# A change to a kernel

A Trainium2 kernel in Tile for eight cores. Each change is traced through the code before it is run; then its result is given, and at the end why.

## The inputs

From the reference program:

~~~python
kernel_name = 'mk_sandwich_d1_jaxref_r8_d1d55c'
~~~

The reference program's inputs, by name, type and shape, before any split over the cores:

~~~text
L0_attn_x: bfloat16 [4, 1024, 128]
L0_attn_W_dq: bfloat16 [128, 32]
L0_attn_W_uq: bfloat16 [32, 128]
L0_attn_W_dkv: bfloat16 [128, 32]
L0_attn_W_uk: bfloat16 [32, 128]
L0_attn_W_uv: bfloat16 [32, 128]
L0_attn_W_o: bfloat16 [128, 128]
L0_ffn_wqkv: bfloat16 [2, 128, 1536]
L0_ffn_q_scale: bfloat16 [2, 64]
L0_ffn_k_scale: bfloat16 [2, 64]
L0_ffn_wo: bfloat16 [2, 512, 128]
L0_ffn_ln_g: bfloat16 [2, 128]
L0_ffn_ln_b: bfloat16 [2, 128]
L0_ffn_w1: bfloat16 [2, 128, 682]
L0_ffn_b1: bfloat16 [2, 682]
L0_ffn_w2: bfloat16 [2, 341, 128]
L0_ffn_b2: bfloat16 [2, 128]
~~~

## The kernel

This version passes the check below.

~~~python
import ml_dtypes
import numpy as np
import concourse.bass as bass
from concourse import mybir
BF = mybir.dt.bfloat16
F32 = mybir.dt.float32
ACT = mybir.ActivationFunctionType
ALU = mybir.AluOpType
S = 1024
T = 580
BASE1 = 448
NEG = -1e30
CHUNKS = [(0, 256), (256, 324)]
def input_shard_spec():
    return {
        "L0_attn_x": (("core_a", "core_b"), None, None),
        "L0_attn_W_uq": (None, "hbm"),
        "L0_attn_W_uk": (None, "hbm"),
        "L0_attn_W_uv": (None, "hbm"),
    }
def _tables():
    D = 64
    half_idx = np.arange(0, D, 2, dtype=np.float64)
    inv = 1.0 / 10000.0 ** (half_idx / D)
    base = (half_idx + 0.4 * D) / (1.4 * D)
    out = np.zeros((2, 4, 128, T), np.float64)
    for h in range(2):
        t = np.arange(T) + h * BASE1
        f = inv[:, None] * t[None, :]
        power = (t - 512) / 32.0
        sc = base[:, None] ** power[None, :]
        c, s = np.cos(f), np.sin(f)
        cq = np.concatenate([c * sc, c * sc], 0)
        sq = np.concatenate([-s * sc, s * sc], 0)
        ck = np.concatenate([c / sc, c / sc], 0)
        sk = np.concatenate([-s / sc, s / sc], 0)
        for i, a in enumerate((cq, sq, ck, sk)):
            out[h, i] = np.concatenate([a, a], 0)
    return out.astype(ml_dtypes.bfloat16)
def _consts():
    ident = np.eye(128)
    r = np.arange(64)[:, None]
    q = np.arange(64)[None, :]
    cur = np.where(q >= r, 0.0, NEG)
    prev = np.where(r >= q, 0.0, NEG)
    none = np.full((64, 64), NEG)
    ev, od, ev0 = np.concatenate([cur, prev]), np.concatenate([prev, cur]), np.concatenate([cur, none])
    rep = lambda m: np.tile(m[:, None, :], (1, 4, 1)).reshape(128, 256)
    mask = np.concatenate([rep(ev), rep(od)], 1)
    mask0 = np.concatenate([rep(ev0), rep(od)], 1)
    k = np.arange(128)[:, None]
    tri = np.where(k <= np.arange(128)[None, :], 0.0, NEG)
    sel16 = np.zeros((128, 8, 16))
    for t in range(8):
        sel16[:64, t, 2 * t] = 1
        sel16[64:, t, 2 * t + 1] = 1
    etop = np.zeros((128, 128))
    etop[:64, :64] = np.eye(64)
    ebot = ident - etop
    onesp = np.zeros((128, 4, 32))
    for a in range(4):
        onesp[:, a, 8 * a:8 * a + 8] = 1
    c = np.concatenate([ident, tri, onesp.reshape(128, 128), np.zeros((128, 128)), etop, ebot, np.ones((128, 128)), sel16.reshape(128, 128), mask, mask0], 1)
    selb = np.zeros((16, 8, 128))
    for t in range(8):
        selb[2 * t, t, :64] = 1
        selb[2 * t + 1, t, 64:] = 1
    return c.astype(ml_dtypes.bfloat16), selb.reshape(16, 1024).astype(ml_dtypes.bfloat16)
def kernel(tc, ins, outs):
    nc = tc.nc
    out = outs[0]
    g = {k.replace("L0_attn_", "a_").replace("L0_ffn_", "f_"): v for k, v in ins.items()}
    PE, DVE, AC, PL, SP = nc.tensor, nc.vector, nc.scalar, nc.gpsimd, nc.sync
    mm = PE.matmul
    pid = nc.partition_id()
    half = pid % 2
    tab_np = _tables()
    cst_np, selb_np = _consts()
    tab_d = nc.inline_tensor(tab_np, name="ropetab")
    cst_d = nc.inline_tensor(cst_np, name="cst")
    selb_d = nc.inline_tensor(selb_np, name="selbt")
    x = g["a_x"]
    BLK = [(b * 128, min(128, T - b * 128)) for b in range(5)]
    import contextlib
    st = contextlib.ExitStack()
    with st:
        cp = st.enter_context(tc.sbuf_pool(name="const", bufs=1))
        wk = st.enter_context(tc.sbuf_pool(name="work", bufs=3))
        sm = st.enter_context(tc.sbuf_pool(name="small", bufs=4))
        def ct(shape, name, dt=BF):
            return cp.tile(shape, dt, name=name)
        xall = ct([128, 8, 128], "xall")
        SP.dma_start(out=xall[:, 0:4, :], in_=x[0, 0:512, :].rearrange("(b p) c -> p b c", p=128))
        wd = ct([128, 64], "wd")
        AC.dma_start(out=wd[:, 0:32], in_=g["a_W_dq"][:, :])
        AC.dma_start(out=wd[:, 32:64], in_=g["a_W_dkv"][:, :])
        cst = ct([128, cst_np.shape[1]], "cst")
        SP.dma_start(out=cst[:, 0:512], in_=cst_d[:, 0:512])
        wu = ct([64, 64], "wu")
        AC.dma_start(out=wu[0:32, :], in_=g["a_W_uq"][:, :])
        AC.dma_start(out=wu[32:64, :], in_=g["a_W_uk"][:, :])
        wuv = ct([64, 64], "wuv")
        AC.dma_start(out=wuv[32:64, :], in_=g["a_W_uv"][:, :])
        SP.dma_start(out=xall[:, 4:8, :], in_=x[0, 512:1024, :].rearrange("(b p) c -> p b c", p=128))
        cs_ = lambda i: cst[:, 128 * i:128 * i + 128]
        ident, tri, zer, etop, ebot, ones = cs_(0), cs_(1), cs_(3), cs_(4), cs_(5), cs_(6)
        onesp = cs_(2).rearrange("p (t c) -> p t c", c=32)
        sel16 = cs_(7).rearrange("p (t c) -> p t c", c=16)
        maskA, mask0 = cst[:, 1024:1536], cst[:, 1536:2048]
        eps = ct([128, 1], "eps", F32)
        DVE.memset(eps[:], 1e-5)
        wup = ct([64, 2, 128], "wup")
        DVE.memset(wup[:], 0)
        VP = ct([128, 8, 8, 32], "VP")
        PL.memset(VP[:, 0:4], 0)
        PL.memset(VP[:, 4:8], 0)
        for p0 in (0, 32):
            w_ = wu[p0:p0 + 32, :].rearrange("p (a j d) -> p a j d", a=2, d=8)
            A_ = wup[p0:p0 + 32, 0, :].rearrange("p (j s) -> p j s", s=32)
            B_ = wup[p0:p0 + 32, 1, :].rearrange("p (j s) -> p j s", s=32)
            DVE.tensor_copy(out=A_[:, :, 0:8], in_=w_[:, 0, :, :])
            DVE.tensor_copy(out=B_[:, 2:4, 0:8], in_=w_[:, 1, 0:2, :])
            DVE.tensor_copy(out=B_[:, 0:2, 0:8], in_=w_[:, 1, 2:4, :])
        def rstd_of(mv, n, m=128):
            r = sm.tile([128, 8], F32, name="rstd")
            AC.activation(out=r[0:m, 0:n], in_=mv[0:m, 0:n, 1], func=ACT.Ln, bias=eps[0:m, :])
            AC.activation(out=r[0:m, 0:n], in_=r[0:m, 0:n], func=ACT.Exp, scale=-0.5)
            return r
        def stats(src, mv, i, m):
            bs = sm.tile([128, 6], F32, name="bnst")
            DVE.bn_stats(out=bs[0:m, :], in_=src)
            DVE.bn_aggr(out=mv[0:m, i, :], in_=bs[0:m, :])
        def lnorm_block(src, m, dst, mv, r, i):
            DVE.tensor_scalar(out=dst, in0=src, scalar1=mv[0:m, i, 0:1], scalar2=r[0:m, i:i + 1], op0=ALU.subtract, op1=ALU.mult)
        AC.preload_act_table_set("natural_log_exp_and_others")
        SL = 1028
        QT = ct([128, 2, S], "QT")
        KT = ct([128, 2, S], "KT")
        every = ct([64, 8, SL], "every")
        OT = ct([64, SL], "OT")
        xnT = ct([128, S], "xnT")
        cT = ct([64, S], "cT")
        DVE.memset(OT[:, S:SL], 0)
        def load_rest():
            L = {}
            L["xown"] = xown = ct([128, 5, 128], "xown")
            SP.dma_start(out=xown[:, 0:4, :], in_=x[0, bass.ds(half * BASE1, 512), :].rearrange("(b p) c -> p b c", p=128))
            SP.dma_start(out=xown[0:64, 4, :], in_=x[0, bass.ds(half * BASE1 + 512, 64), :])
            SP.dma_start(out=xown[64:68, 4, :], in_=x[0, 576:580, :])
            L["woa"] = woa = ct([64, 2, 128], "woa")
            SP.dma_start(out=woa[:], in_=g["a_W_o"][:, :].rearrange("(r p) c -> p r c", p=64))
            SP.dma_start(out=cst[:, 512:2048], in_=cst_d[:, 512:2048])
            L["selb"] = ct([16, 1024], "selb")
            SP.dma_start(out=L["selb"][:], in_=selb_d[:, :])
            qk4 = ct([4, 64], "qk4")
            SP.dma_start(out=qk4[0:2, :], in_=g["f_q_scale"][:, :])
            SP.dma_start(out=qk4[2:4, :], in_=g["f_k_scale"][:, :])
            vec6 = ct([6, 128], "vec6")
            SP.dma_start(out=vec6[0:2, :], in_=g["f_ln_g"][:, :])
            SP.dma_start(out=vec6[2:4, :], in_=g["f_ln_b"][:, :])
            SP.dma_start(out=vec6[4:6, :], in_=g["f_b2"][:, :])
            b1r = ct([2, 682], "b1r")
            SP.dma_start(out=b1r[:], in_=g["f_b1"][:, :])
            L["b2r"] = ct([1, 128], "b2r")
            SP.dma_start(out=L["b2r"][:], in_=g["f_b2"][1:2, :])
            tabs = ct([128, 4, T], "tabs")
            SP.dma_start(out=tabs[:], in_=tab_d[bass.ds(half, 1), :, :, :].rearrange("o k p t -> p (o k) t"))
            for nm, shp in (("wq", [128, 1536]), ("wsw", [128, 16, 2, 32]), ("wo", [128, 4, 128]), ("w1", [128, 682]), ("w2", [114, 3, 128])):
                L[nm] = [ct(shp, f"{nm}{l}") for l in range(2)]
            for l in range(2):
                SP.dma_start(out=L["wq"][l][:], in_=g["f_wqkv"][l, :, :])
                wv_ = L["wq"][l][:, 0:1024].rearrange("p (h two d) -> p h two d", two=2, d=32)
                PL.tensor_copy(out=L["wsw"][l][:, :, 0, :], in_=wv_[:, :, 1, :])
                PL.tensor_copy(out=L["wsw"][l][:, :, 1, :], in_=wv_[:, :, 0, :])
                SP.dma_start(out=L["wo"][l][:], in_=g["f_wo"][l, :, :].rearrange("(c p) n -> p c n", p=128))
                SP.dma_start(out=L["w1"][l][:], in_=g["f_w1"][l, :, :])
                SP.dma_start(out=L["w2"][l][0:114, 0:2, :], in_=g["f_w2"][l, 0:228, :].rearrange("(c p) n -> p c n", p=114))
                SP.dma_start(out=L["w2"][l][0:113, 2, :], in_=g["f_w2"][l, 228:341, :])
            svd = ct([4, 2, 2, 64], "svd")
            for r in range(2):
                DVE.tensor_copy(out=svd[:, 0, r, :], in_=qk4[:])
                DVE.tensor_copy(out=svd[:, 1, r, 0:32], in_=qk4[:, 32:64])
                DVE.tensor_copy(out=svd[:, 1, r, 32:64], in_=qk4[:, 0:32])
            vp = ps1.tile([128, 64], F32, name="od", bufs=2)
            mm(vp[:, 0:4], lhsT=svd[:, 0, :, :].rearrange("p r d -> p (r d)"), rhs=ident[0:4, 0:4], start=True, stop=True)
            mm(vp[:, 4:8], lhsT=svd[:, 1, :, :].rearrange("p r d -> p (r d)"), rhs=ident[0:4, 0:4], start=True, stop=True)
            mm(vp[:, 8:14], lhsT=vec6[:], rhs=ident[0:6, 0:6], start=True, stop=True)
            i = 14
            for h2 in range(2):
                for (o_, n_) in HC:
                    mm(vp[0:n_, i:i + 2], lhsT=b1r[:, 341 * h2 + o_:341 * h2 + o_ + n_], rhs=ident[0:2, 0:2], start=True, stop=True)
                    i += 2
            vt_ = ct([128, 32], "vecT", F32)
            DVE.tensor_copy(out=vt_[:, 0:14], in_=vp[:, 0:14])
            DVE.tensor_copy(out=vt_[0:113, 14:26], in_=vp[0:113, 14:26])
            DVE.tensor_copy(out=vt_[96:114, 14:18], in_=vp[96:114, 14:18])
            DVE.tensor_copy(out=vt_[96:114, 20:24], in_=vp[96:114, 20:24])
            L["col"] = lambda i: vt_[:, i:i + 1]
            L["tabl"] = [ct([128, 4, T], "tabl0"), tabs]
            for l in range(2):
                for i, c_ in enumerate((l, 4 + l, 2 + l, 6 + l)):
                    DVE.tensor_scalar(out=L["tabl"][l][:, i, :], in0=tabs[:, i, :], scalar1=vt_[:, c_:c_ + 1], scalar2=None, op0=ALU.mult)
            return L
        HC = [(0, 114), (114, 114), (228, 113)]
        cc_ctx = []
        with tc.psum_pool(name="ps1", bufs=1) as ps1:
            for hb in range(2):
                mv = sm.tile([128, 4, 2], F32, name="mv1")
                for b in range(4):
                    stats(xall[:, 4 * hb + b, :], mv, b, 128)
                r = rstd_of(mv, 4)
                tp = ps1.tile([128, 512], BF, name="od", bufs=2)
                for b in range(4):
                    xn = wk.tile([128, 128], BF, name="xn")
                    lnorm_block(xall[:, 4 * hb + b, :], 128, xn[:], mv, r, b)
                    PE.transpose(tp[:, 128 * b:128 * b + 128], xn[:], ident)
                cs = slice(512 * hb, 512 * hb + 512)
                DVE.tensor_copy(out=xnT[:, cs], in_=tp[:])
                cps = ps1.tile([64, 512], F32, name="od", bufs=2)
                mm(cps[:], lhsT=wd[:], rhs=xnT[:, cs], start=True, stop=True)
                DVE.tensor_copy(out=cT[:, cs], in_=cps[:])
                for ab in range(2):
                    for p0, dst in ((0, QT), (32, KT)):
                        pp = ps1.tile([128, 512], F32, name="od", bufs=2)
                        mm(pp[:], lhsT=wup[p0:p0 + 32, ab, :], rhs=cT[p0:p0 + 32, cs], start=True, stop=True)
                        if p0 == 0 or hb == 1:
                            DVE.tensor_copy(out=dst[:, ab, cs], in_=pp[:])
                        else:
                            AC.copy(out=dst[:, ab, cs], in_=pp[:])
                vp_ = ps1.tile([128, 4, 64], F32, name="od", bufs=2)
                for b in range(4):
                    mm(vp_[:, b, :], lhsT=cT[32:64, 512 * hb + 128 * b:512 * hb + 128 * b + 128], rhs=wuv[32:64, :], start=True, stop=True)
                for a in range(2):
                    for j in range(4):
                        DVE.tensor_copy(out=VP[:, 4 * hb:4 * hb + 4, 4 * a + j, 8 * j:8 * j + 8], in_=vp_[:, :, 32 * a + 8 * j:32 * a + 8 * j + 8])
            def attn1(qc):
                od = ps1.tile([128, 512], F32, name="od", bufs=2)
                nkb = 4 * (qc + 1)
                for kb in range(nkb):
                    q0 = max(0, 128 * kb - 512 * qc)
                    n = 512 - q0
                    diag = kb >= 4 * qc
                    for j in range(4):
                        sp = ps1.tile([128, 2, 512], F32, name="sp", bufs=3)
                        for ab, rt in ((0, j), (1, (j + 2) % 4)):
                            rr = slice(32 * rt, 32 * rt + 32)
                            mm(sp[:, ab, 0:n], lhsT=KT[rr, ab, 128 * kb:128 * kb + 128], rhs=QT[rr, ab, 512 * qc + q0:512 * qc + 512], start=True, stop=not diag, tile_position=(32 * rt, 0))
                        if diag:
                            for ab in range(2):
                                mm(sp[:, ab, 0:128], lhsT=ident, rhs=tri, start=False, stop=True)
                        pt = wk.tile([128, 2, 512], BF, name="pt", bufs=4)
                        AC.activation(out=pt[:, :, 0:n], in_=sp[:, :, 0:n], func=ACT.Exp, scale=float(1.0 / np.sqrt(8.0)))
                        fl = dict(start=(kb == 0 and j == 0), stop=(kb == nkb - 1 and j == 3))
                        mm(od[0:32, q0:512], lhsT=VP[:, kb, j, :], rhs=pt[:, 0, 0:n], tile_position=(0, 0), **fl)
                        mm(od[32:64, q0:512], lhsT=VP[:, kb, 4 + j, :], rhs=pt[:, 1, 0:n], tile_position=(0, 32), **fl)
                        mm(od[64:96, q0:512], lhsT=onesp[:, j, :], rhs=pt[:, 0, 0:n], tile_position=(0, 64), **fl)
                        mm(od[96:128, q0:512], lhsT=onesp[:, j, :], rhs=pt[:, 1, 0:n], tile_position=(0, 96), **fl)
                ld = wk.tile([64, 512], F32, name="ld", bufs=2)
                AC.activation(out=ld[:], in_=od[64:128, :], func=ACT.Ln)
                AC.activation(out=ld[:], in_=ld[:], func=ACT.Exp, scale=-1.0)
                DVE.tensor_tensor(out=OT[:, 512 * qc:512 * qc + 512], in0=od[0:64, :], in1=ld[:], op=ALU.mult)
            attn1(0)
            L = load_rest()
            attn1(1)
        with tc.collective(replica_groups=[list(range(8))], shared_outs=[every[:]], sems=2) as cc:
            i0 = cc.remote_dma_broadcast_einops(every[:, :, 0:512], OT[:, 0:512], remote_sem=cc.sems[0], repeat="R p f -> S p R f")
            i1 = cc.remote_dma_broadcast_einops(every[:, :, 512:SL], OT[:, 512:SL], remote_sem=cc.sems[1], repeat="R p f -> S p R f")
            cc.wait_inc(cc.sems[0], i0, acquire=[every[:, :, 0:512]])
            cc.wait_inc(cc.sems[1], i1, acquire=[every[:, :, 512:SL]])
        xown, woa, selb, b2r, col = L["xown"], L["woa"], L["selb"], L["b2r"], L["col"]
        wq, wsw, wo, w1, w2, tabl = (L[k] for k in ("wq", "wsw", "wo", "w1", "w2", "tabl"))
        lng = lambda l: col(8 + l)
        lnb = lambda l: col(10 + l)
        b2c = lambda l: col(12 + l)
        b1 = lambda l, i, n: col(14 + 2 * i + l)[0:n, :]
        ps = st.enter_context(tc.psum_pool(name="ps2", bufs=1))
        def pst(shape, dt=F32, name="mm", bufs=5):
            return ps.tile(shape, dt, name=name, bufs=bufs)
        XS = [ct([128, 64 + T + 2], f"XS{l}") for l in range(2)]
        kT = [ct([128, 4, 64 + T], f"kT{l}") for l in range(2)]
        qT = [ct([128, 4, T], f"qT{l}") for l in range(2)]
        VO = [ct([128, 5, 512], f"VO{l}") for l in range(2)]
        VE = [ct([128, 6, 512], f"VE{l}") for l in range(2)]
        OTn = [ct([128, 4, 1 + T], f"OTn{l}") for l in range(2)]
        hT2 = [ct([128, T], f"hT2{l}") for l in range(2)]
        uT = [ct([114, 3, T], f"uT{l}") for l in range(2)]
        z1 = ct([128, 5, 128], "z1", F32)
        for l in range(2):
            PL.memset(XS[l][:, 0:65], 0)
            PL.memset(XS[l][:, 64 + T:66 + T], 0)
            PL.memset(kT[l][:, :, 0:64], 0)
            PL.memset(OTn[l][:, :, 0:1], 0)
            PL.memset(VE[l][64:128, 0, :], 0)
        pp_ = PE.partition_id()
        ebase = (pp_ // 2) * (2 * SL) + (pp_ % 2) * BASE1
        evf = every[:].rearrange("p r f -> p (r f)")
        yA = pst([128, 4, 128])
        yB = pst([128, 128])
        ysl = lambda b: yA[:, b, :] if b < 4 else yB[:]
        mv2 = sm.tile([128, 5, 2], F32, name="mv2", bufs=2)
        DVE.memset(mv2[:], 1.0)
        mv3 = sm.tile([128, 5, 2], F32, name="mv2", bufs=2)
        DVE.memset(mv3[:], 1.0)
        for b, (ub, m) in enumerate(BLK):
            for r in range(2):
                mm(ysl(b)[0:m, :], lhsT=evf[:, bass.ds(ebase + r * SL + ub, m)], rhs=woa[:, r, :], start=(r == 0), stop=(r == 1))
            stats(ysl(b)[0:m, :], mv2, b, m)
        r2 = rstd_of(mv2, 5)
        for b, (ub, m) in enumerate(BLK):
            DVE.scalar_tensor_tensor(out=z1[0:m, b, :], in0=ysl(b)[0:m, :], scalar=r2[0:m, b:b + 1], in1=xown[0:m, b, :], op0=ALU.mult, op1=ALU.add)
            stats(z1[0:m, b, :], mv3, b, m)
        r3 = rstd_of(mv3, 5)
        mr = sm.tile([128, 5], F32, name="mr", bufs=1)
        DVE.tensor_tensor(out=mr[:], in0=mv2[:, :, 0], in1=r2[:, 0:5], op=ALU.mult)
        tpA = pst([128, 512], BF)
        tpB = pst([128, 128], BF)
        for b, (ub, m) in enumerate(BLK):
            hn = wk.tile([128, 128], BF, name="hn")
            lnorm_block(z1[0:m, b, :], m, hn[0:m, :], mv3, r3, b)
            PE.transpose(tpA[:, ub:ub + m] if b < 4 else tpB[:, 0:m], hn[0:m, :], ident[0:m, 0:m])
        for tp_, u0, n in ((tpA, 0, 256), (tpA, 256, 256), (tpB, 512, 68)):
            c0 = u0 % 512
            DVE.tensor_copy(out=XS[0][0:64, 64 + u0:64 + u0 + n], in_=tp_[0:64, c0:c0 + n])
            AC.copy(out=XS[0][64:128, 65 + u0:65 + u0 + n], in_=tp_[64:128, c0:c0 + n])
        x1 = ct([128, 5, 128], "x1", F32)
        for b, (ub, m) in enumerate(BLK):
            PL.tensor_scalar(out=x1[0:m, b, :], in0=z1[0:m, b, :], scalar1=mr[0:m, b:b + 1], scalar2=None, op0=ALU.subtract)
        res = ct([128, 5, 128], "res")
        PL.memset(res[:, 4, :], 0)
        def cblks(c):
            u0, n = CHUNKS[c]
            return [(b, ub, m) for b, (ub, m) in enumerate(BLK) if u0 <= ub < u0 + n]
        def stage_a(l, c):
            u0, n = CHUNKS[c]
            X = XS[l]
            hx = X[:, 64 + u0:64 + u0 + n]
            ss = pst([16, 512], name="ss", bufs=1)
            sums = []
            for t in range(8):
                A = pst([128, 512])
                mm(A[:, 0:n], lhsT=wq[l][:, 128 * t:128 * t + 128], rhs=hx, start=True, stop=True)
                B = pst([128, 512])
                mm(B[:, 0:n], lhsT=wsw[l][:, 2 * t:2 * t + 2, :, :].rearrange("p a b c -> p (a b c)"), rhs=hx, start=True, stop=True)
                sq = wk.tile([128, 324], BF, name="sq")
                AC.activation(out=sq[:, 0:n], in_=A[:, 0:n], func=ACT.Square)
                mm(ss[:, 0:n], lhsT=sel16[:, t, :], rhs=sq[:, 0:n], start=(t == 0), stop=(t == 7))
                i = 0 if t < 4 else 2
                a_ = wk.tile([128, 324], BF, name="ra")
                b_ = wk.tile([128, 324], BF, name="rb")
                DVE.tensor_tensor(out=a_[:, 0:n], in0=A[:, 0:n], in1=tabl[l][:, i, u0:u0 + n], op=ALU.mult)
                DVE.tensor_tensor(out=b_[:, 0:n], in0=B[:, 0:n], in1=tabl[l][:, i + 1, u0:u0 + n], op=ALU.mult)
                s_ = wk.tile([128, 324], BF, name="rs", bufs=12)
                PL.tensor_tensor(out=s_[:, 0:n], in0=a_[:, 0:n], in1=b_[:, 0:n], op=ALU.add)
                sums.append(s_)
            rc = wk.tile([16, 324], F32, name="rc")
            DVE.tensor_scalar_max(rc[:, 0:n], ss[:, 0:n], 1e-24)
            rl = wk.tile([16, 324], F32, name="rl")
            AC.activation(out=rl[:, 0:n], in_=rc[:, 0:n], func=ACT.Ln)
            rn = wk.tile([16, 324], BF, name="rn")
            AC.activation(out=rn[:, 0:n], in_=rl[:, 0:n], func=ACT.Exp, scale=-0.5)
            for t in (4, 0, 5, 1, 6, 2, 7, 3):
                R = pst([128, 512])
                mm(R[:, 0:n], lhsT=selb[:, 128 * t:128 * t + 128], rhs=rn[:, 0:n], start=True, stop=True)
                dst = qT[l][:, t, u0:u0 + n] if t < 4 else kT[l][:, t - 4, 64 + u0:64 + u0 + n]
                DVE.tensor_tensor(out=dst, in0=R[:, 0:n], in1=sums[t][:, 0:n], op=ALU.mult)
        def stage_v(l, c):
            X = XS[l]
            for b, ub, m in cblks(c):
                vps = pst([128, 512])
                mm(vps[0:m, :], lhsT=X[:, 64 + ub:64 + ub + m], rhs=wq[l][:, 1024:1536], start=True, stop=True)
                AC.copy(out=VO[l][0:m, b, :], in_=vps[0:m, :])
                PL.tensor_copy(out=VE[l][0:64, b, :], in_=VO[l][0:64, b, :])
                if m == 128:
                    PL.tensor_copy(out=VE[l][64:128, b + 1, :], in_=VO[l][64:128, b, :])
        def stage_b(l, c):
            groups = []
            for b, ub, m in cblks(c):
                ws = [(2 * b, 64, 128)]
                nq = min(64, T - 64 * (2 * b + 1))
                ws.append((2 * b + 1, nq, 64 + nq))
                groups.append((b, ws))
            pend = None
            def fin(b, ws, pt):
                ncol = sum(4 * nq for _, nq, _ in ws)
                ot = pst([128, 512])
                dn = pst([128, 512])
                for par in range(2):
                    c0 = 0
                    for wi, (w, nq, nk) in enumerate(ws):
                        mm(dn[64 * par:64 * par + 64, c0:c0 + 4 * nq], lhsT=ones[0:nk, 0:64], rhs=pt[0:nk, par, c0:c0 + 4 * nq], start=True, stop=True)
                        c0 += 4 * nq
                for par in range(2):
                    c0 = 0
                    for wi, (w, nq, nk) in enumerate(ws):
                        V_ = VE[l] if wi == 0 else VO[l]
                        for hp in range(4):
                            h = 2 * hp + par
                            mm(ot[64 * par:64 * par + 64, c0:c0 + nq], lhsT=V_[0:nk, b, 64 * h:64 * h + 64], rhs=pt[0:nk, par, c0:c0 + nq], start=True, stop=True)
                            c0 += nq
                ld = wk.tile([128, 512], F32, name="lld")
                AC.activation(out=ld[:, 0:ncol], in_=dn[:, 0:ncol], func=ACT.Ln)
                AC.activation(out=ld[:, 0:ncol], in_=ld[:, 0:ncol], func=ACT.Exp, scale=-1.0)
                c0 = 0
                for wi, (w, nq, nk) in enumerate(ws):
                    DVE.tensor_tensor(out=OTn[l][:, :, 1 + 64 * w:1 + 64 * w + nq], in0=ot[:, c0:c0 + 4 * nq].rearrange("p (h q) -> p h q", q=nq), in1=ld[:, c0:c0 + 4 * nq].rearrange("p (h q) -> p h q", q=nq), op=ALU.mult)
                    c0 += 4 * nq
            for b, ws in groups:
                ncol = sum(4 * nq for _, nq, _ in ws)
                sp = pst([128, 2, 512], name="sp", bufs=1)
                mk = mask0 if b == 0 else maskA
                for par in range(2):
                    c0 = 0
                    for wi, (w, nq, nk) in enumerate(ws):
                        mrhs = mk[:, 256 * wi:256 * wi + 256].rearrange("p (h q) -> p h q", q=64)[:, :, 0:nq]
                        mm(sp[:, par, c0:c0 + 4 * nq].rearrange("p (h q) -> p h q", q=nq), lhsT=ident, rhs=mrhs, start=(wi == 0), stop=False, skip_group_check=True)
                        c0 += 4 * nq
                for wi, (w, nq, nk) in enumerate(ws):
                    for hp in range(4):
                        c0 = 256 * wi + hp * nq
                        for par in range(2):
                            pr = slice(64 * par, 64 * par + 64)
                            last = wi == len(ws) - 1 and hp == 3
                            qx = qT[l][pr, hp, 64 * w:64 * w + nq]
                            if wi == 1:
                                mm(sp[0:nk, par, c0:c0 + nq], lhsT=kT[l][pr, hp, 64 * w:64 * w + nk], rhs=qx, start=False, stop=last, skip_group_check=True)
                            else:
                                for hf in range(2):
                                    kk = 64 * (w + 1 - hf)
                                    mm(sp[64 * hf:64 * hf + 64, par, c0:c0 + nq], lhsT=kT[l][pr, hp, kk:kk + 64], rhs=qx, start=False, stop=last, skip_group_check=True, tile_position=(64 * par, 64 * hf))
                pt = wk.tile([128, 2, 512], BF, name="lpt")
                AC.activation(out=pt[:, :, 0:ncol], in_=sp[:, :, 0:ncol], func=ACT.Exp, scale=8.0)
                if pend:
                    fin(*pend)
                pend = (b, ws, pt)
            fin(*pend)
        def ln_chunk(srcs, mvname="mvc"):
            mv = sm.tile([128, 3, 2], F32, name=mvname)
            DVE.memset(mv[:], 1.0)
            for i, (s_, m) in enumerate(srcs):
                stats(s_, mv, i, m)
            return mv, rstd_of(mv, len(srcs))
        def stage_c(l, c):
            X = XS[l]
            u0, n = CHUNKS[c]
            H = pst([128, 4, 128])
            blks = cblks(c)
            for i, (b, ub, m) in enumerate(blks):
                for hf in range(2):
                    cs = slice(64 * hf, 64 * hf + 64)
                    for hp in range(4):
                        mm(H[0:m, i, cs], lhsT=OTn[l][:, hp, 1 + ub - hf:1 + ub - hf + m], rhs=wo[l][:, hp, cs], start=(hp == 0), stop=False)
                    mm(H[0:m, i, cs], lhsT=X[:, 64 + ub:64 + ub + m], rhs=ident[:, cs], start=False, stop=True)
            mv, r = ln_chunk([(H[0:m, i, :], m) for i, (b, ub, m) in enumerate(blks)])
            tp = pst([128, 512], BF)
            for i, (b, ub, m) in enumerate(blks):
                hn = wk.tile([128, 128], BF, name="hn")
                lnorm_block(H[0:m, i, :], m, hn[0:m, :], mv, r, i)
                PE.transpose(tp[:, 128 * i:128 * i + m], hn[0:m, :], ident[0:m, 0:m])
            DVE.tensor_scalar(out=hT2[l][:, u0:u0 + n], in0=tp[:, 0:n], scalar1=lng(l), scalar2=lnb(l), op0=ALU.mult, op1=ALU.add)
        def stage_d(l, c):
            u0, n = CHUNKS[c]
            for c_, (o_, n_) in enumerate(HC):
                G = pst([128, 512])
                mm(G[0:n_, 0:n], lhsT=w1[l][:, 341 + o_:341 + o_ + n_], rhs=hT2[l][:, u0:u0 + n], start=True, stop=True)
                gl = wk.tile([114, 324], BF, name="gl")
                AC.activation(out=gl[0:n_, 0:n], in_=G[0:n_, 0:n], func=ACT.Gelu, bias=b1(l, 3 + c_, n_))
                Ap = pst([128, 512])
                mm(Ap[0:n_, 0:n], lhsT=w1[l][:, o_:o_ + n_], rhs=hT2[l][:, u0:u0 + n], start=True, stop=True)
                DVE.scalar_tensor_tensor(out=uT[l][0:n_, c_, u0:u0 + n], in0=Ap[0:n_, 0:n], scalar=b1(l, c_, n_), in1=gl[0:n_, 0:n], op0=ALU.add, op1=ALU.mult)
            AC.preload_act_table_set("natural_log_exp_and_others")
        def stage_e(l, c):
            X = XS[l]
            u0, n = CHUNKS[c]
            if l == 0:
                xo = pst([128, 512])
                for hp in range(4):
                    mm(xo[:, 0:n], lhsT=wo[l][:, hp, :], rhs=OTn[l][:, hp, 1 + u0:1 + u0 + n], start=(hp == 0), stop=False)
                mm(xo[:, 0:n], lhsT=etop, rhs=X[:, 64 + u0:64 + u0 + n], start=False, stop=False)
                mm(xo[:, 0:n], lhsT=ebot, rhs=X[:, 65 + u0:65 + u0 + n], start=False, stop=False)
                for c_, (o_, n_) in enumerate(HC):
                    mm(xo[:, 0:n], lhsT=w2[l][0:n_, c_, :], rhs=uT[l][0:n_, c_, u0:u0 + n], start=False, stop=(c_ == 2))
                DVE.tensor_scalar(out=XS[1][0:64, 64 + u0:64 + u0 + n], in0=xo[0:64, 0:n], scalar1=b2c(l)[0:64, :], scalar2=None, op0=ALU.add)
                DVE.tensor_scalar(out=XS[1][64:128, 65 + u0:65 + u0 + n], in0=xo[64:128, 0:n], scalar1=b2c(l)[64:128, :], scalar2=None, op0=ALU.add)
            else:
                y = pst([128, 4, 128])
                blks = cblks(c)
                for i, (b, ub, m) in enumerate(blks):
                    for hp in range(4):
                        mm(y[0:m, i, :], lhsT=OTn[l][:, hp, 1 + ub:1 + ub + m], rhs=wo[l][:, hp, :], start=(hp == 0), stop=False)
                    mm(y[0:m, i, :], lhsT=X[:, 64 + ub:64 + ub + m], rhs=etop, start=False, stop=False)
                    mm(y[0:m, i, :], lhsT=X[:, 65 + ub:65 + ub + m], rhs=ebot, start=False, stop=False)
                    for c_, (o_, n_) in enumerate(HC):
                        mm(y[0:m, i, :], lhsT=uT[l][0:n_, c_, ub:ub + m], rhs=w2[l][0:n_, c_, :], start=False, stop=False)
                    mm(y[0:m, i, :], lhsT=ones[0:1, 0:m], rhs=b2r[0:1, :], start=False, stop=True)
                mv, r = ln_chunk([(y[0:m, i, :], m) for i, (b, ub, m) in enumerate(blks)])
                for i, (b, ub, m) in enumerate(blks):
                    t = wk.tile([128, 128], F32, name="t1")
                    lnorm_block(y[0:m, i, :], m, t[0:m, :], mv, r, i)
                    DVE.tensor_tensor(out=res[0:m, b, :], in0=t[0:m, :], in1=x1[0:m, b, :], op=ALU.add)
        with tc.manual_schedule(engines={mybir.EngineType.Activation}):
            stage_a(0, 0)
            stage_v(0, 0)
            stage_b(0, 0)
            stage_a(0, 1)
            stage_c(0, 0)
            stage_d(0, 0)
            stage_e(0, 0)
            stage_v(0, 1)
            stage_b(0, 1)
            stage_a(1, 0)
            stage_v(1, 0)
            stage_c(0, 1)
            stage_d(0, 1)
            stage_e(0, 1)
            stage_b(1, 0)
            stage_a(1, 1)
            stage_c(1, 0)
            stage_d(1, 0)
            stage_e(1, 0)
            stage_v(1, 1)
            stage_b(1, 1)
            stage_c(1, 1)
            stage_d(1, 1)
            stage_e(1, 1)
        allr = ct([128, 8, 640], "allr")
        with tc.collective(replica_groups=[list(range(8))], shared_outs=[allr[:]], sems=1) as cc:
            (recv,) = cc.sems
            inc = cc.remote_dma_broadcast_einops(allr[:], res[:].rearrange("p b c -> p (b c)"), remote_sem=recv, repeat="R p f -> S p R f")
            cc.wait_inc(recv, inc, acquire=[allr[:]])
        engs = [SP, AC]
        for bt in range(4):
            e = engs[bt % 2]
            a0 = allr[:, 2 * bt, :].rearrange("p (b c) -> p b c", c=128)
            a1 = allr[:, 2 * bt + 1, :].rearrange("p (b c) -> p b c", c=128)
            e.dma_start(out=out[bt, 0:512, :].rearrange("(b p) c -> p b c", p=128), in_=a0[:, 0:4, :])
            e.dma_start(out=out[bt, 512:580, :], in_=a0[0:68, 4, :])
            e.dma_start(out=out[bt, 580:704, :], in_=a1[4:128, 1, :])
            e.dma_start(out=out[bt, 704:960, :].rearrange("(b p) c -> p b c", p=128), in_=a1[:, 2:4, :])
            e.dma_start(out=out[bt, 960:1024, :], in_=a1[0:64, 4, :])
~~~

## The check

Each version is built for the chip and then run in the instruction-level simulator with its race detector on. The run must end, and the outputs must be finite and agree with the reference within bounds. A version can fail by a data race, a semaphore race, a deadlock, NaN or inf, wrong values, a read of memory that it has not written, or a refusal by the build. The simulator fills memory that was never written with NaN and refuses most reads of bytes that still belong to an earlier tile. Tile gives a tile its slot at its first write; tiles of one tag take their slots in the order in which the code first writes them, while other ready work may be reordered; a deadlock over slots is found when the kernel is built. The race detector takes semaphore waits and drains, with what follows from them, as order. Queue order serves between TensorE's matmuls and transposes, except in the row-tile case below; on another engine it does not order a compute instruction's write after an earlier compute instruction's read, whatever the distance. It also counts as data races, when nothing orders them, two engines on one PSUM bank and 32-partition quadrant, reads included; two matmuls from different row tiles of one tiling mode into one bank and quadrant; and two Pool instructions in which different Q7 cores both read or both write the same 16 partitions, the cores being counted from each operand's start partition. A wait on an engine's compute instruction covers its earlier compute instructions. Most reads of SBUF or PSUM bytes last written under another tensor's name are refused, padding included.

## Change 1, to the kernel above

~~~diff
--- before.py
+++ after.py
@@ -109,6 +109,8 @@
         maskA, mask0 = cst[:, 1024:1536], cst[:, 1536:2048]
         eps = ct([128, 1], "eps", F32)
         DVE.memset(eps[:], 1e-5)
+        zf = ct([128, 512], "zf")
+        DVE.memset(zf[:], 0)
         wup = ct([64, 2, 128], "wup")
         DVE.memset(wup[:], 0)
         VP = ct([128, 8, 8, 32], "VP")
@@ -233,6 +235,10 @@
                 for a in range(2):
                     for j in range(4):
                         DVE.tensor_copy(out=VP[:, 4 * hb:4 * hb + 4, 4 * a + j, 8 * j:8 * j + 8], in_=vp_[:, :, 32 * a + 8 * j:32 * a + 8 * j + 8])
+            for i in range(18):
+                wf = ps1.tile([128, 2, 512], F32, name="sp", bufs=3)
+                for ab in range(2):
+                    mm(wf[:, ab, :], lhsT=zf[:, 0:128], rhs=zf[:], start=True, stop=True)
             def attn1(qc):
                 od = ps1.tile([128, 512], F32, name="od", bufs=2)
                 nkb = 4 * (qc + 1)
@@ -255,6 +261,9 @@
                         mm(od[32:64, q0:512], lhsT=VP[:, kb, 4 + j, :], rhs=pt[:, 1, 0:n], tile_position=(0, 32), **fl)
                         mm(od[64:96, q0:512], lhsT=onesp[:, j, :], rhs=pt[:, 0, 0:n], tile_position=(0, 64), **fl)
                         mm(od[96:128, q0:512], lhsT=onesp[:, j, :], rhs=pt[:, 1, 0:n], tile_position=(0, 96), **fl)
+                        if not fl["stop"]:
+                            nf = 256 if n == 512 else 128
+                            mm(od[:, 512 - nf:512], lhsT=zf[:, 0:128], rhs=zf[:, 0:nf], start=False, stop=False, skip_group_check=True)
                 ld = wk.tile([64, 512], F32, name="ld", bufs=2)
                 AC.activation(out=ld[:], in_=od[64:128, :], func=ACT.Ln)
                 AC.activation(out=ld[:], in_=ld[:], func=ACT.Exp, scale=-1.0)
@@ -294,42 +303,46 @@
         pp_ = PE.partition_id()
         ebase = (pp_ // 2) * (2 * SL) + (pp_ % 2) * BASE1
         evf = every[:].rearrange("p r f -> p (r f)")
-        yA = pst([128, 4, 128])
-        yB = pst([128, 128])
-        ysl = lambda b: yA[:, b, :] if b < 4 else yB[:]
-        mv2 = sm.tile([128, 5, 2], F32, name="mv2", bufs=2)
-        DVE.memset(mv2[:], 1.0)
-        mv3 = sm.tile([128, 5, 2], F32, name="mv2", bufs=2)
-        DVE.memset(mv3[:], 1.0)
-        for b, (ub, m) in enumerate(BLK):
-            for r in range(2):
-                mm(ysl(b)[0:m, :], lhsT=evf[:, bass.ds(ebase + r * SL + ub, m)], rhs=woa[:, r, :], start=(r == 0), stop=(r == 1))
-            stats(ysl(b)[0:m, :], mv2, b, m)
-        r2 = rstd_of(mv2, 5)
-        for b, (ub, m) in enumerate(BLK):
-            DVE.scalar_tensor_tensor(out=z1[0:m, b, :], in0=ysl(b)[0:m, :], scalar=r2[0:m, b:b + 1], in1=xown[0:m, b, :], op0=ALU.mult, op1=ALU.add)
-            stats(z1[0:m, b, :], mv3, b, m)
-        r3 = rstd_of(mv3, 5)
-        mr = sm.tile([128, 5], F32, name="mr", bufs=1)
-        DVE.tensor_tensor(out=mr[:], in0=mv2[:, :, 0], in1=r2[:, 0:5], op=ALU.mult)
-        tpA = pst([128, 512], BF)
-        tpB = pst([128, 128], BF)
-        for b, (ub, m) in enumerate(BLK):
-            hn = wk.tile([128, 128], BF, name="hn")
-            lnorm_block(z1[0:m, b, :], m, hn[0:m, :], mv3, r3, b)
-            PE.transpose(tpA[:, ub:ub + m] if b < 4 else tpB[:, 0:m], hn[0:m, :], ident[0:m, 0:m])
-        for tp_, u0, n in ((tpA, 0, 256), (tpA, 256, 256), (tpB, 512, 68)):
-            c0 = u0 % 512
-            DVE.tensor_copy(out=XS[0][0:64, 64 + u0:64 + u0 + n], in_=tp_[0:64, c0:c0 + n])
-            AC.copy(out=XS[0][64:128, 65 + u0:65 + u0 + n], in_=tp_[64:128, c0:c0 + n])
         x1 = ct([128, 5, 128], "x1", F32)
-        for b, (ub, m) in enumerate(BLK):
-            PL.tensor_scalar(out=x1[0:m, b, :], in0=z1[0:m, b, :], scalar1=mr[0:m, b:b + 1], scalar2=None, op0=ALU.subtract)
-        res = ct([128, 5, 128], "res")
-        PL.memset(res[:, 4, :], 0)
         def cblks(c):
             u0, n = CHUNKS[c]
             return [(b, ub, m) for b, (ub, m) in enumerate(BLK) if u0 <= ub < u0 + n]
+        def stage_x(c):
+            u0, n = CHUNKS[c]
+            blks = cblks(c)
+            k = len(blks)
+            mva = sm.tile([128, 3, 2], F32, name="mvc")
+            mvb = sm.tile([128, 3, 2], F32, name="mvc")
+            DVE.memset(mva[:], 1.0)
+            DVE.memset(mvb[:], 1.0)
+            ys = []
+            for i, (b, ub, m) in enumerate(blks):
+                y = pst([128, 128])
+                for r in range(2):
+                    mm(y[0:m, :], lhsT=evf[:, bass.ds(ebase + r * SL + ub, m)], rhs=woa[:, r, :], start=(r == 0), stop=(r == 1))
+                stats(y[0:m, :], mva, i, m)
+                ys.append(y)
+            ra = rstd_of(mva, k)
+            for i, (b, ub, m) in enumerate(blks):
+                DVE.scalar_tensor_tensor(out=z1[0:m, b, :], in0=ys[i][0:m, :], scalar=ra[0:m, i:i + 1], in1=xown[0:m, b, :], op0=ALU.mult, op1=ALU.add)
+                stats(z1[0:m, b, :], mvb, i, m)
+            rb = rstd_of(mvb, k)
+            tp = pst([128, 512], BF)
+            for i, (b, ub, m) in enumerate(blks):
+                hn = wk.tile([128, 128], BF, name="hn")
+                lnorm_block(z1[0:m, b, :], m, hn[0:m, :], mvb, rb, i)
+                PE.transpose(tp[:, 128 * i:128 * i + m], hn[0:m, :], ident[0:m, 0:m])
+            e = DVE.tensor_copy if c == 0 else AC.copy
+            e(out=XS[0][0:64, 64 + u0:64 + u0 + n], in_=tp[0:64, 0:n])
+            e(out=XS[0][64:128, 65 + u0:65 + u0 + n], in_=tp[64:128, 0:n])
+            mr = sm.tile([128, 3], F32, name="mr", bufs=2)
+            PL.tensor_tensor(out=mr[:], in0=mva[:, :, 0], in1=ra[:, 0:3], op=ALU.mult)
+            for i, (b, ub, m) in enumerate(blks):
+                PL.tensor_scalar(out=x1[0:m, b, :], in0=z1[0:m, b, :], scalar1=mr[0:m, i:i + 1], scalar2=None, op0=ALU.subtract)
+        stage_x(0)
+        stage_x(1)
+        res = ct([128, 5, 128], "res")
+        PL.memset(res[:, 4, :], 0)
         def stage_a(l, c):
             u0, n = CHUNKS[c]
             X = XS[l]
@@ -342,12 +355,14 @@
                 B = pst([128, 512])
                 mm(B[:, 0:n], lhsT=wsw[l][:, 2 * t:2 * t + 2, :, :].rearrange("p a b c -> p (a b c)"), rhs=hx, start=True, stop=True)
                 sq = wk.tile([128, 324], BF, name="sq")
+                ab_ = wk.tile([128, 324], BF, name="ab")
+                AC.copy(out=ab_[:, 0:n], in_=A[:, 0:n])
                 AC.activation(out=sq[:, 0:n], in_=A[:, 0:n], func=ACT.Square)
                 mm(ss[:, 0:n], lhsT=sel16[:, t, :], rhs=sq[:, 0:n], start=(t == 0), stop=(t == 7))
                 i = 0 if t < 4 else 2
                 a_ = wk.tile([128, 324], BF, name="ra")
                 b_ = wk.tile([128, 324], BF, name="rb")
-                DVE.tensor_tensor(out=a_[:, 0:n], in0=A[:, 0:n], in1=tabl[l][:, i, u0:u0 + n], op=ALU.mult)
+                DVE.tensor_tensor(out=a_[:, 0:n], in0=ab_[:, 0:n], in1=tabl[l][:, i, u0:u0 + n], op=ALU.mult)
                 DVE.tensor_tensor(out=b_[:, 0:n], in0=B[:, 0:n], in1=tabl[l][:, i + 1, u0:u0 + n], op=ALU.mult)
                 s_ = wk.tile([128, 324], BF, name="rs", bufs=12)
                 PL.tensor_tensor(out=s_[:, 0:n], in0=a_[:, 0:n], in1=b_[:, 0:n], op=ALU.add)
@@ -442,19 +457,19 @@
         def stage_c(l, c):
             X = XS[l]
             u0, n = CHUNKS[c]
-            H = pst([128, 4, 128])
             blks = cblks(c)
+            Hs = [pst([128, 128]) for _ in blks]
             for i, (b, ub, m) in enumerate(blks):
                 for hf in range(2):
                     cs = slice(64 * hf, 64 * hf + 64)
                     for hp in range(4):
-                        mm(H[0:m, i, cs], lhsT=OTn[l][:, hp, 1 + ub - hf:1 + ub - hf + m], rhs=wo[l][:, hp, cs], start=(hp == 0), stop=False)
-                    mm(H[0:m, i, cs], lhsT=X[:, 64 + ub:64 + ub + m], rhs=ident[:, cs], start=False, stop=True)
-            mv, r = ln_chunk([(H[0:m, i, :], m) for i, (b, ub, m) in enumerate(blks)])
+                        mm(Hs[i][0:m, cs], lhsT=OTn[l][:, hp, 1 + ub - hf:1 + ub - hf + m], rhs=wo[l][:, hp, cs], start=(hp == 0), stop=False)
+                    mm(Hs[i][0:m, cs], lhsT=X[:, 64 + ub:64 + ub + m], rhs=ident[:, cs], start=False, stop=True)
+            mv, r = ln_chunk([(Hs[i][0:m, :], m) for i, (b, ub, m) in enumerate(blks)])
             tp = pst([128, 512], BF)
             for i, (b, ub, m) in enumerate(blks):
                 hn = wk.tile([128, 128], BF, name="hn")
-                lnorm_block(H[0:m, i, :], m, hn[0:m, :], mv, r, i)
+                lnorm_block(Hs[i][0:m, :], m, hn[0:m, :], mv, r, i)
                 PE.transpose(tp[:, 128 * i:128 * i + m], hn[0:m, :], ident[0:m, 0:m])
             DVE.tensor_scalar(out=hT2[l][:, u0:u0 + n], in0=tp[:, 0:n], scalar1=lng(l), scalar2=lnb(l), op0=ALU.mult, op1=ALU.add)
         def stage_d(l, c):
@@ -482,21 +497,43 @@
                 DVE.tensor_scalar(out=XS[1][0:64, 64 + u0:64 + u0 + n], in0=xo[0:64, 0:n], scalar1=b2c(l)[0:64, :], scalar2=None, op0=ALU.add)
                 DVE.tensor_scalar(out=XS[1][64:128, 65 + u0:65 + u0 + n], in0=xo[64:128, 0:n], scalar1=b2c(l)[64:128, :], scalar2=None, op0=ALU.add)
             else:
-                y = pst([128, 4, 128])
                 blks = cblks(c)
+                Ys = [pst([128, 128]) for _ in blks]
                 for i, (b, ub, m) in enumerate(blks):
                     for hp in range(4):
-                        mm(y[0:m, i, :], lhsT=OTn[l][:, hp, 1 + ub:1 + ub + m], rhs=wo[l][:, hp, :], start=(hp == 0), stop=False)
-                    mm(y[0:m, i, :], lhsT=X[:, 64 + ub:64 + ub + m], rhs=etop, start=False, stop=False)
-                    mm(y[0:m, i, :], lhsT=X[:, 65 + ub:65 + ub + m], rhs=ebot, start=False, stop=False)
+                        mm(Ys[i][0:m, :], lhsT=OTn[l][:, hp, 1 + ub:1 + ub + m], rhs=wo[l][:, hp, :], start=(hp == 0), stop=False)
+                    mm(Ys[i][0:m, :], lhsT=X[:, 64 + ub:64 + ub + m], rhs=etop, start=False, stop=False)
+                    mm(Ys[i][0:m, :], lhsT=X[:, 65 + ub:65 + ub + m], rhs=ebot, start=False, stop=False)
                     for c_, (o_, n_) in enumerate(HC):
-                        mm(y[0:m, i, :], lhsT=uT[l][0:n_, c_, ub:ub + m], rhs=w2[l][0:n_, c_, :], start=False, stop=False)
-                    mm(y[0:m, i, :], lhsT=ones[0:1, 0:m], rhs=b2r[0:1, :], start=False, stop=True)
-                mv, r = ln_chunk([(y[0:m, i, :], m) for i, (b, ub, m) in enumerate(blks)])
+                        mm(Ys[i][0:m, :], lhsT=uT[l][0:n_, c_, ub:ub + m], rhs=w2[l][0:n_, c_, :], start=False, stop=False)
+                    mm(Ys[i][0:m, :], lhsT=ones[0:1, 0:m], rhs=b2r[0:1, :], start=False, stop=True)
+                mv, r = ln_chunk([(Ys[i][0:m, :], m) for i, (b, ub, m) in enumerate(blks)])
                 for i, (b, ub, m) in enumerate(blks):
                     t = wk.tile([128, 128], F32, name="t1")
-                    lnorm_block(y[0:m, i, :], m, t[0:m, :], mv, r, i)
+                    lnorm_block(Ys[i][0:m, :], m, t[0:m, :], mv, r, i)
                     DVE.tensor_tensor(out=res[0:m, b, :], in0=t[0:m, :], in1=x1[0:m, b, :], op=ALU.add)
+        allr = [ct([128, 8, 256], "allr0"), ct([128, 8, 384], "allr1")]
+        engs = [SP, AC]
+        def gather(c):
+            A_ = allr[c]
+            nb = 2 + c
+            with tc.collective(replica_groups=[list(range(8))], shared_outs=[A_[:]], sems=1) as cc:
+                (recv,) = cc.sems
+                inc = cc.remote_dma_broadcast_einops(A_[:], res[:, 2 * c:2 * c + nb, :].rearrange("p b c -> p (b c)"), remote_sem=recv, repeat="R p f -> S p R f")
+                cc.wait_inc(recv, inc, acquire=[A_[:]])
+            V = A_[:].rearrange("p (t h) (b c) -> p h t b c", h=2, c=128)
+            def st_(e, h, b0, k, p0, m, t0):
+                for bt in range(4):
+                    o = out[bt, t0:t0 + k * m, :].rearrange("(b p) c -> p b c", p=m)
+                    e.dma_start(out=o, in_=V[p0:p0 + m, h, bt, b0:b0 + k, :])
+            if c == 0:
+                st_(SP, 0, 0, 2, 0, 128, 0)
+                st_(SP, 1, 1, 1, 4, 124, 580)
+            else:
+                st_(SP, 0, 0, 2, 0, 128, 256)
+                st_(AC, 1, 0, 2, 0, 128, 704)
+                st_(SP, 0, 2, 1, 0, 68, 512)
+                st_(AC, 1, 2, 1, 0, 64, 960)
         with tc.manual_schedule(engines={mybir.EngineType.Activation}):
             stage_a(0, 0)
             stage_v(0, 0)
@@ -517,23 +554,10 @@
             stage_c(1, 0)
             stage_d(1, 0)
             stage_e(1, 0)
+            gather(0)
             stage_v(1, 1)
             stage_b(1, 1)
             stage_c(1, 1)
             stage_d(1, 1)
             stage_e(1, 1)
-        allr = ct([128, 8, 640], "allr")
-        with tc.collective(replica_groups=[list(range(8))], shared_outs=[allr[:]], sems=1) as cc:
-            (recv,) = cc.sems
-            inc = cc.remote_dma_broadcast_einops(allr[:], res[:].rearrange("p b c -> p (b c)"), remote_sem=recv, repeat="R p f -> S p R f")
-            cc.wait_inc(recv, inc, acquire=[allr[:]])
-        engs = [SP, AC]
-        for bt in range(4):
-            e = engs[bt % 2]
-            a0 = allr[:, 2 * bt, :].rearrange("p (b c) -> p b c", c=128)
-            a1 = allr[:, 2 * bt + 1, :].rearrange("p (b c) -> p b c", c=128)
-            e.dma_start(out=out[bt, 0:512, :].rearrange("(b p) c -> p b c", p=128), in_=a0[:, 0:4, :])
-            e.dma_start(out=out[bt, 512:580, :], in_=a0[0:68, 4, :])
-            e.dma_start(out=out[bt, 580:704, :], in_=a1[4:128, 1, :])
-            e.dma_start(out=out[bt, 704:960, :].rearrange("(b p) c -> p b c", p=128), in_=a1[:, 2:4, :])
-            e.dma_start(out=out[bt, 960:1024, :], in_=a1[0:64, 4, :])
+        gather(1)
~~~

### Trace

1. The hunks, in order.
 - A const tile `zf` [128, 512] bf16 is added, with a DVE memset.
 - 18 warm-up tiles `wf` use tag "sp" (3 bufs of 2 banks) in `ps1`, written by two matmuls each.
 - In `attn1`, a zero matmul into `od[:, 512 - nf:512]` follows each j step that is not the last.
 - The out-projection block becomes `stage_x(c)`, run for c = 0 and 1. It uses tags "mm", "mvc", "rstd", "hn" and "mr" and the buffers `z1`, `x1`, `XS[0]`.
 - `stage_a` gains `ab_`, an ACT copy of `A`, which DVE then reads.
 - `stage_c` and layer-1 `stage_e` use one PSUM tile per block instead of one per chunk.
 - The final collective becomes `gather(0)` and `gather(1)`, with `allr` split into 256 and 384 columns.

2. `zf` and the warm-up. `DVE.memset(zf[:], 0)` writes all 512 columns, so `zf[:, 0:128]` and `zf[:]` are written under their own name. Each `wf[:, ab, :]` is 512 fp32, one bank. Banks in `ps1` are 3·2 + 2 = 8, as before. Trips 0, 1 and 2 take the three slots; trips 3 to 17 reuse them with only PE accessors, as does the first `sp`. Could the hand-over from `wf` to `sp` be a row-tile conflict? `wf` spans all 128 rows, while `sp` uses 32-row tiles, which is a different tiling mode. The conflict counted is between row tiles of one mode, so TensorE queue order serves here.

3. The zero matmul in `attn1`. Does it disturb the sum in `od`? For qc=0, kb=0, j=0: n=512 and nf=256, so it writes columns 256 to 512 with start=False. The four quadrant matmuls with start=True have just covered columns 0 to 512, so the written bits are set and zero is added. For kb=1: n=384, nf=128, columns 384 to 512. For kb=3: n=128, nf=128, the same columns. The last step, kb=nkb-1 and j=3, is skipped by `if not fl["stop"]`. Later starts do not occur, since start needs kb=0 and j=0. The contraction rows are all 128 in both the `od` matmuls and this one, so there is one row tile. The value stays finite and unchanged.

4. PSUM in `stage_x`. "mm" has 5 bufs, "ss" takes 1 bank and "sp" 2, making 8. Chunk 0 has blocks 0 and 1: two `y` and one `tp`. Chunk 1 has blocks 2, 3 and 4: three `y` and one `tp`. Tile serializes PE and DVE on each bank. The `y` tiles free after `scalar_tensor_tensor`, before any later need that would close a cycle.

5. `stage_x` statistics for c=0. Here k = 2. `mva` is [128, 3, 2], memset to 1.0, so column 2 is written. `ra = rstd_of(mva, k)` allocates `sm.tile([128, 8], F32, name="rstd")` and runs `AC.activation(out=r[0:m, 0:n], ...)` with m=128 and n=2. The second activation has the same range. Only columns 0 and 1 of `ra` are ever written.

6. Who reads `ra`? `scalar=ra[0:m, i:i + 1]` reads i = 0 and 1, both written. Then `PL.tensor_tensor(out=mr[:], in0=mva[:, :, 0], in1=ra[:, 0:3], op=ALU.mult)` reads columns 0, 1 and 2 for either chunk. For c=0, is column 2 written by anything else? `rstd_of` is the sole writer, and no memset covers the tile. The old code matched, since `rstd_of(mv2, 5)` was followed by `r2[:, 0:5]`.

7. What lies in column 2. Tag "rstd" has 4 slots in `sm`. Earlier users are the two phase-1 tiles, which wrote columns 0:4. If `ra` takes a fresh slot, column 2 holds never-written memory, filled with NaN. If it takes a slot from phase 1, column 2 holds bytes last written by the earlier tile, a read that is refused. No slot choice makes the bytes `ra`'s own. The product goes to `mr[:, 2]`, which the c=0 loop does not use, since `scalar1=mr[0:m, i:i + 1]` stops at i=1. The read itself is nonetheless made, on every core and every schedule.

8. For c=1, k = 3, so columns 0 to 2 are written, with `rstd_of` covering all 128 partitions. Block 4 has m=68; rows 68 and up of `mva` keep 1.0. That chunk closes.

9. `stage_a`. `ab_[:, 0:n]` is written by ACT before DVE reads the same columns, a legal SBUF operand. `stage_c` and layer-1 `stage_e`: three tiles plus `tp` at most, within 5. `rstd_of(mv, len(srcs))` is read only at columns i < len.

10. `gather`. c=0 sends `res[:, 0:2, :]`, 256 columns; c=1 sends `res[:, 2:5, :]`, 384 columns, with block 4 covered by its memset and the write of 68 rows. Output rows: 0–256, 580–704 (second half, block 1, partitions 4 to 127: 448 + 132 = 580), then 256–512, 704–960, 512–580 and 960–1024. All 1024 rows are covered once. `gather(0)` follows `stage_e(1, 0)`, which writes blocks 0 and 1. The unseen lines of the collective helper are not guessed at.

11. Weighing. The warm-up, the zero matmuls, the bank counts and the output map close. The read of `ra[:, 0:3]` after a write of two columns is certain on every schedule and comes early, in `stage_x(0)`. The NaN it may carry stays in a column that nothing uses, so the first fault is expected to be the unwritten read itself, with NaN on the way as the nearest alternative.

Verdict before the run: it reads memory that it has not written, or goes out of bounds (chance of passing: 4 in 100).

### Result

The version read memory that it had not written, or went out of bounds.

~~~text
concourse.bass_interp.WorkerFailure: Worker process crashed during simulation: 1 (exit code 1), 2 (exit code 1), 3 (exit code 1), 4 (exit code 1), 5 (exit code 1), 6 (exit code 1), 7 (exit code 1)
Worker 1 raised RuntimeError: Attempt to read data for sbuf tensor rstd_1005 (id: 134) accessed memory that's partially uninitialized
(The other workers' errors are in this exception's `raised`, and on stderr.)
~~~

## Trying a fix

Step 6 found this fault: `rstd_1005` is `ra` of `stage_x(0)`, partially uninitialized because its column 2 is read and never written. A repair can bound the product that fills `mr` by `k`; all its later readers stop there, so no extra memset is needed.

~~~diff
--- before.py
+++ after.py
@@ -337,5 +337,5 @@
             e(out=XS[0][64:128, 65 + u0:65 + u0 + n], in_=tp[64:128, 0:n])
             mr = sm.tile([128, 3], F32, name="mr", bufs=2)
-            PL.tensor_tensor(out=mr[:], in0=mva[:, :, 0], in1=ra[:, 0:3], op=ALU.mult)
+            PL.tensor_tensor(out=mr[:, 0:k], in0=mva[:, 0:k, 0], in1=ra[:, 0:k], op=ALU.mult)
             for i, (b, ub, m) in enumerate(blks):
                 PL.tensor_scalar(out=x1[0:m, b, :], in0=z1[0:m, b, :], scalar1=mr[0:m, i:i + 1], scalar2=None, op0=ALU.subtract)
~~~

With `k` = 2 and 3 the product reads exactly the columns that `rstd_of` wrote, and `mr[:, i:i + 1]` reads only columns it filled. No tile, slot or engine changes. `ra` depends on the first collective, so `attn1` had already run on the failing worker. What remains is a fault later on, most likely around `gather(0)` inside the manually scheduled block; its output map and column counts close, so a pass is expected. Chance of passing: 85 in 100.

The patched version passed the check.

The run confirms that bounding the product by `k` removes the refused read and that no later fault was hidden behind it; the patched version was not run on a chip. The patch cures the fault. It adds no order and gives up no part of the change. The other `rstd` readers stay below the count passed, so no second place needs mending.

## Why change 1 failed

The rule comes from the check: most reads of SBUF or PSUM may touch only bytes written under the tile's own name, even where the result is unused. Before the change, `rstd_of(mv2, 5)` wrote all five columns that `r2[:, 0:5]` read. On a chip the stray product goes into `mr[:, 2]`, which the loop for c = 0 does not read; by the code the result is not altered, so only the checker objects (not run on a chip).

The trace in hindsight. The verdict was right. Steps 5 and 6 decided it and hold. Step 7 left open whether column 2 was fresh or an earlier tile's bytes; "partially uninitialized" fits bytes that do not count as written for this tile. The run also settles that the refusal comes before any NaN is reported. Step 7's "on every core" is shown for worker 1; workers 2 to 7 are listed as crashed too, but their errors are not printed, and worker 8 is not listed. Step 10 rested in part on the collective helper, which is not printed; the patched version, with `gather` unchanged, passed.

To carry over. When a block is split into chunks of differing size, compare every slice of a helper's result with the count passed to the helper, for the smallest chunk too, even where the surplus columns are never used.
